# Retiming of the GpSimd output gathers and of one Vector finish step around the start of the attention phase

A Trainium2 kernel in raw Bass, reviewed for correctness before it was run.

## The reference

~~~python
import numpy as np
import jax
import jax.numpy as jnp
def _softmax(x, axis=-1):
    return jax.nn.softmax(x, axis=axis)
def _gelu(x):
    return jax.nn.gelu(x, approximate=True)
def _silu(x):
    return jax.nn.silu(x)
def _sigmoid(x):
    return jax.nn.sigmoid(x)
def _layernorm(x, axis=-1, eps=1e-05):
    m = jnp.mean(x, axis=axis, keepdims=True)
    v = jnp.var(x, axis=axis, keepdims=True)
    return (x - m) / jnp.sqrt(v + eps)
def _scatter_add(tgt, idx, src, axis=0):
    return tgt.at[idx].add(src)
def _segment_sum(src, seg, n):
    return jax.ops.segment_sum(src, seg, n)
kernel_name = 'mk_macaron_d1_jaxref_r8_0dc3fc'
def setup_inputs(seed: int=0):
    np.random.seed(seed)
    _w = jnp.asarray
    def _L0_attn_setup():
        import jax, jax.numpy as jnp
        import numpy as np
        HIDDEN = 128
        NUM_HEADS = 16
        HEAD_DIM = HIDDEN // NUM_HEADS
        WINDOW = 512
        def _sliding_window_mask(seq_len, window_size):
            return jnp.ones((seq_len, seq_len), dtype=jnp.float32)
        key = jax.random.key(seed)
        ks = jax.random.split(key, 5)
        B, S = (2, 256)
        hidden_states = jax.random.normal(ks[0], (B, S, HIDDEN), dtype=jnp.float32)
        scale = 1.0 / np.sqrt(HIDDEN)
        Wq = jax.random.normal(ks[1], (HIDDEN, HIDDEN), dtype=jnp.float32) * scale
        Wk = jax.random.normal(ks[2], (HIDDEN, HIDDEN), dtype=jnp.float32) * scale
        Wv = jax.random.normal(ks[3], (HIDDEN, HIDDEN), dtype=jnp.float32) * scale
        Wo = jax.random.normal(ks[4], (HIDDEN, HIDDEN), dtype=jnp.float32) * scale
        return {'hidden_states': hidden_states, 'Wq': Wq, 'Wk': Wk, 'Wv': Wv, 'Wo': Wo}
    _L0_attn_in = _L0_attn_setup()
    def _L0_ffn_setup():
        import jax, jax.numpy as jnp
        import numpy as np
        TOP_K = 2
        NUM_EXPERTS = 8
        DIM = 128
        HIDDEN = 352
        BS, SLEN = (2, 128)
        def _grouped_ffn(x, w1, w2, w3, counts):
            num_experts = w1.shape[0]
            ends = jnp.cumsum(counts)
            starts = ends - counts
            t = jnp.arange(x.shape[0])
            out = jnp.zeros((x.shape[0], w2.shape[-1]), x.dtype)
            for e in range(num_experts):
                m = ((t >= starts[e]) & (t < ends[e])).astype(x.dtype)[:, None]
                xe = x * m
                h = jax.nn.silu(xe @ w1[e]) * (xe @ w3[e])
                out = out + h @ w2[e] * m
            return out
        key = jax.random.key(seed)
        k = jax.random.split(key, 5)
        std = 0.02
        return {'x': jax.random.normal(k[0], (BS, SLEN, DIM), jnp.float32), 'gate_w': jax.random.normal(k[1], (NUM_EXPERTS, DIM), jnp.float32) * std, 'expert_bias': jnp.zeros((NUM_EXPERTS,), jnp.float32), 'w1': jax.random.normal(k[2], (NUM_EXPERTS, DIM, HIDDEN), jnp.float32) * std, 'w2': jax.random.normal(k[3], (NUM_EXPERTS, HIDDEN, DIM), jnp.float32) * std, 'w3': jax.random.normal(k[4], (NUM_EXPERTS, DIM, HIDDEN), jnp.float32) * std}
    _L0_ffn_in = _L0_ffn_setup()
    _d = {'L0_attn_hidden_states': _L0_attn_in['hidden_states'], 'L0_attn_Wq': _L0_attn_in['Wq'], 'L0_attn_Wk': _L0_attn_in['Wk'], 'L0_attn_Wv': _L0_attn_in['Wv'], 'L0_attn_Wo': _L0_attn_in['Wo'], 'L0_ffn_gate_w': _L0_ffn_in['gate_w'], 'L0_ffn_expert_bias': _L0_ffn_in['expert_bias'], 'L0_ffn_w1': _L0_ffn_in['w1'], 'L0_ffn_w2': _L0_ffn_in['w2'], 'L0_ffn_w3': _L0_ffn_in['w3']}
    _x0 = _d['L0_attn_hidden_states']
    _d['L0_attn_hidden_states'] = jax.random.normal(jax.random.fold_in(jax.random.key(seed), 1), (16, 256, 128), dtype=_x0.dtype)
    del _x0
    return _d
def reference(L0_attn_hidden_states, L0_attn_Wq, L0_attn_Wk, L0_attn_Wv, L0_attn_Wo, L0_ffn_gate_w, L0_ffn_expert_bias, L0_ffn_w1, L0_ffn_w2, L0_ffn_w3):
    def _L0_attn_ref(hidden_states, Wq, Wk, Wv, Wo):
        import jax, jax.numpy as jnp
        import numpy as np
        HIDDEN = 128
        NUM_HEADS = 16
        HEAD_DIM = HIDDEN // NUM_HEADS
        WINDOW = 512
        def _sliding_window_mask(seq_len, window_size):
            return jnp.ones((seq_len, seq_len), dtype=jnp.float32)
        B, S, H = hidden_states.shape
        nH, hd = (NUM_HEADS, HEAD_DIM)
        def proj(W):
            y = jnp.einsum('bsh,oh->bso', hidden_states, W)
            return y.reshape(B, S, nH, hd).transpose(0, 2, 1, 3)
        q, k, v = (proj(Wq), proj(Wk), proj(Wv))
        scores = jnp.einsum('bnsd,bntd->bnst', q, k) / np.sqrt(hd)
        mask = _sliding_window_mask(S, WINDOW)
        scores = jnp.where(mask == 0, -jnp.inf, scores)
        attn = jax.nn.softmax(scores, axis=-1)
        out = jnp.einsum('bnst,bntd->bnsd', attn, v)
        out = out.transpose(0, 2, 1, 3).reshape(B, S, H)
        return jnp.einsum('bsh,oh->bso', out, Wo)
    def _L0_ffn_ref(x, gate_w, expert_bias, w1, w2, w3):
        import jax, jax.numpy as jnp
        import numpy as np
        TOP_K = 2
        NUM_EXPERTS = 8
        DIM = 128
        HIDDEN = 352
        BS, SLEN = (2, 128)
        def _grouped_ffn(x, w1, w2, w3, counts):
            num_experts = w1.shape[0]
            ends = jnp.cumsum(counts)
            starts = ends - counts
            t = jnp.arange(x.shape[0])
            out = jnp.zeros((x.shape[0], w2.shape[-1]), x.dtype)
            for e in range(num_experts):
                m = ((t >= starts[e]) & (t < ends[e])).astype(x.dtype)[:, None]
                xe = x * m
                h = jax.nn.silu(xe @ w1[e]) * (xe @ w3[e])
                out = out + h @ w2[e] * m
            return out
        bs, slen, dim = x.shape
        num_experts = gate_w.shape[0]
        xf = x.reshape(bs * slen, dim)
        scores = jax.nn.softmax((xf @ gate_w.T).astype(jnp.float32), axis=-1)
        _, sel = jax.lax.top_k(scores + expert_bias, TOP_K)
        top_scores = jnp.take_along_axis(scores, sel, axis=1).reshape(-1)
        sel_flat = sel.reshape(-1)
        counts = jnp.zeros((num_experts,), jnp.int32).at[sel_flat].add(1)
        order = jnp.argsort(sel_flat, stable=True)
        top_scores_sorted = top_scores[order]
        token_idx = order // TOP_K
        routed = xf[token_idx] * top_scores_sorted[:, None].astype(xf.dtype)
        routed_out = _grouped_ffn(routed, w1, w2, w3, counts)
        out = jnp.zeros_like(xf).at[token_idx].add(routed_out)
        return out.reshape(bs, slen, dim)
    x = L0_attn_hidden_states
    x = x + 0.5 * _L0_ffn_ref(_layernorm(x, axis=-1), L0_ffn_gate_w, L0_ffn_expert_bias, L0_ffn_w1, L0_ffn_w2, L0_ffn_w3)
    x = x + _L0_attn_ref(_layernorm(x, axis=-1), L0_attn_Wq, L0_attn_Wk, L0_attn_Wv, L0_attn_Wo)
    x = x + 0.5 * _L0_ffn_ref(_layernorm(x, axis=-1), L0_ffn_gate_w, L0_ffn_expert_bias, L0_ffn_w1, L0_ffn_w2, L0_ffn_w3)
    return x
_drawn_inputs = setup_inputs
def setup_inputs(seed=0):
    import zlib
    import numpy as np
    out = dict(_drawn_inputs(seed))
    spreads = {'L0_ffn_expert_bias': (0.0, 0.8)}
    factors = {'L0_ffn_gate_w': 8.0, 'L0_ffn_w1': 8.0, 'L0_ffn_w2': 8.0, 'L0_ffn_w3': 8.0}
    for name, (base, spread) in spreads.items():
        noise = np.random.default_rng([zlib.crc32(name.encode()), seed]).standard_normal(out[name].shape)
        drawn = base * np.exp(spread * noise) if base else spread * noise
        out[name] = jnp.asarray(drawn.astype(out[name].dtype))
    for name, factor in factors.items():
        out[name] = (out[name] * factor).astype(out[name].dtype)
    return out
~~~

## The kernel before

This version passed the check below.

Parts that the change does not touch are left out, as marked.

~~~python
from contextlib import ExitStack
import concourse.bass as bass
import numpy as np
from concourse import mybir
P = 128
BATCH, SEQ, D = 16, 256, 128
HEADS, HD = 16, 8
PAIRS = HEADS // 2
EXPERTS, HIDDEN, TOP_K = 8, 352, 2
TILES = BATCH * SEQ // P
HALVES = 2
TH = TILES // HALVES
NB = BATCH // HALVES
NT = TOP_K * TH + EXPERTS - 1
NP = TOP_K * TH // 2
NS = EXPERTS - 1
NL = NP + NS
HC = -(-HIDDEN // P)
HT = HIDDEN - (HC - 1) * P
WROW = 2 * HIDDEN + HC * D
WRING = 4
LN_EPS = 1e-5
FAR = 1e30
TWO_ONES = float(np.uint32(0x3F803F80).view(np.float32))
RG = TH // 4
RING = 4
XR = 16
LEAD = 5
KT = TOP_K * TH
NTERM = 7
STACK = HD * NTERM
ROWS = 64
F32, BF16, I32 = mybir.dt.float32, mybir.dt.bfloat16, mybir.dt.int32
ALU, ACT, AX = mybir.AluOpType, mybir.ActivationFunctionType, mybir.AxisListType
C_ID, C_BEFORE, C_ONES = 0, P, 2 * P
C_REV = 3 * P
C_STEP = C_REV + EXPERTS
C_TILE = C_STEP + TH
C_SEG = C_TILE + NL
C_PART = C_SEG + EXPERTS * TH
C_TOK = C_PART + 1
C_IOTA = C_TOK + KT
C_END = C_IOTA + P
def constants():
# ... lines 45 to 52 left out
    c[:, C_SEG:C_PART] = np.tile(np.arange(TH) > 0, EXPERTS)
# ... lines 54 to 69 left out
def build(nc, x, xt, wq, wk, wv, wo, gate, bias, experts, consts, out):
    with ExitStack() as ctx:
        def sb(name, shape, dt=F32):
            return ctx.enter_context(nc.sbuf_tensor(name, shape, dt))
        def sem(name):
            return ctx.enter_context(nc.semaphore(name))
        X = sb("X", [P, TILES, D])
        CT = sb("CT", [P, C_END])
        WR = sb("WR", [P, WRING, WROW])
        GATE = sb("GATE", [P, EXPERTS])
        BIAS = sb("BIAS", [P, EXPERTS])
# ... lines 81 to 107 left out
        over = sb("over", [P, EXPERTS, TH])
        passed = sb("passed", [P, NL, EXPERTS])
        slot_f = sb("slot_f", [P, TOP_K, TH])
        slot = [sb(f"slot{h}", [P, TOP_K, TH], I32) for h in range(HALVES)]
        expert_f = sb("expert_f", [P, NL])
        expert = [sb(f"expert{h}", [P, NL], I32) for h in range(HALVES)]
        rows = sb("rows", [P, TOP_K, TH, D])
        pos, tile_of = sb("pos", [P, KT], I32), sb("tile_of", [P, KT], I32)
# ... lines 116 to 129 left out
        routed_rows = [nc.dram_tensor(f"routed_rows{h}", [TOP_K * TH * P, D], F32).ap() for h in range(HALVES)]
        slots_out = [nc.dram_tensor(f"slots_out{h}", [NT * P, D], F32).ap() for h in range(HALVES)]
        WQ, WK, WV, WO = (sb(n, [P, D]) for n in ("WQ", "WK", "WV", "WO"))
# ... lines 133 to 136 left out
        QS = [sb(f"QS{q}", [P, PAIRS, SEQ], BF16) for q in range(3)]
        KS = [sb(f"KS{q}", [P, PAIRS, SEQ], BF16) for q in range(3)]
        V1 = [sb(f"V1_{q}", [P, 2, HEADS, 32]) for q in range(4)]
        PT = sb("PT", [P, 4, 2, 2, SEQ])
# ... lines 141 to 146 left out
        scratch = nc.dram_tensor("stacks", [2, 2, 2, PAIRS, HD, NTERM, SEQ], BF16).ap()
        banks = ctx.enter_context(nc.psum_tensor("banks", [P, 8, 512], F32))
        PS = [banks[:, b, :] for b in range(8)]
        MAXIMA = (PS[3], PS[4], PS[7])
# ... lines 151 to 170 left out
        GC = 4
# ... lines 172 to 178 left out
        s_mrow = [sem(f"s_mrow{q}") for q in range(3)]
        s_s, s_max, s_nm, s_nmt, s_nmte = (sem(n) for n in ("s_s", "s_max", "s_nm", "s_nmt", "s_nmte"))
        s_sc, s_exp2, s_av, s_ove = (sem(n) for n in ("s_sc", "s_exp2", "s_av", "s_ove"))
        s_ot, s_on, s_ont, s_onte, s_proj, s_add = (sem(n) for n in ("s_ot", "s_on", "s_ont", "s_onte",
                                                                     "s_proj", "s_add"))
# ... lines 184 to 208 left out
        def norm_root(eng, n, h, t, rstd):
# ... lines 210 to 214 left out
            yield
        def finish(eng, n, h, *chunks):
            per = TH // GC
            for c in chunks:
# ... lines 219 to 235 left out
        def route_vector(eng, g, h):
# ... lines 237 to 340 left out
            for c in range(2):
# ... lines 342 to 352 left out
                yield
            for first, last, end in ((0, NP, last_pair), (NP, NL, last_single)):
                ne = [P, last - first, EXPERTS]
                link(eng, eng.tensor_tensor(passed[:, first:last, :],
# ... lines 357 to 382 left out
        def route_tensor(eng, g):
# ... lines 384 to 386 left out
            if g == 2:
                eng.wait_ge(s_max, 2 * PAIRS * BATCH)
            wait(eng, s_lge, min(g + 1, 2))
            wait(eng, s_lgread, 2 * g)
# ... lines 391 to 431 left out
        def load_of(i):
            g, j = i // NL, i % NL
            if j % 3 == 2:
                return g, NP + j // 3, 1, (2 * NP + j // 3) * P
# ... lines 436 to 441 left out
        def gathers_in(eng, g):
            h = g % HALVES
            eng.wait_ge(s_idx, g + 1)
            for c in range(RG):
                eng.wait_ge(s_xn[c], 16 * TOP_K * (g + 1))
            for i in range(g * NL, (g + 1) * NL):
                _, l, w, row = load_of(i)
                wait(eng, s_xt, i - XR + 1)
# ... lines 450 to 459 left out
        def gather_out(eng, g, n):
            h, t, k = g % HALVES, n // TOP_K, n % TOP_K
            if n == 0:
                eng.wait_ge(s_lg, 2)
                for r in range(RING):
                    eng.wait_ge(s_st[r], stored((g + 1) * NL - 1 - (((g + 1) * NL - 1 - r) % RING)))
            if n % (KT // GC) == 0:
                wait(eng, s_comb, GC * (g - 1) + n * GC // KT + 1)
# ... lines 468 to 503 left out
        def expert_tensor(eng, first, last, *sides, between=()):
# ... lines 505 to 531 left out
            def down(i):
# ... lines 533 to 536 left out
                for a in range(w):
                    for c in range(HC):
                        k = P if c < HC - 1 else HT
                        done = eng.matmul(PS[1][:, a * D:(a + 1) * D],
                                          hidT[0:k, i % 2, (c * w + a) * P:(c * w + a + 1) * P],
# ... lines 542 to 594 left out
        def maxima_of(n, u):
            m, pair = n + 1 + (u >= 3), (u + 5) % PAIRS
            return (m, pair) if 1 <= m < BATCH else None
        def turn_normed(eng, m, bank):
            for i in range(2):
# ... lines 600 to 638 left out
        def largest(eng, f):
            pair, e = f // 2 % PAIRS, f % 2
            eng.wait_ge(s_s, f + 1)
            eng.tensor_reduce(mx[:, :, e, pair], maxima_bank(f)[:, :].rearrange("p (q n) -> p q n", q=2),
                              AX.X, ALU.max).then_inc(s_max, 1)
        def maxima_bank(f):
            return PS[7] if f < 2 * PAIRS else MAXIMA[f % 3]
        def prologue_tensor(eng):
            for m in range(2):
                if m == 0:
                    eng.wait_ge(s_wa, 64)
                    eng.wait_ge(s_vzero, 14)
                    eng.wait_ge(s_lgread, 2 * HALVES)
                else:
                    eng.wait_ge(s_ve, m)
                eng.wait_ge(s_xa, 2 * (m + 1))
# ... lines 655 to 699 left out
        def attention_tensor(eng, side, ticks):
            for n in range(-1, BATCH + 1):
                ahead, nxt, now, done = (0 <= n + 3 < BATCH, 0 <= n + 1 < BATCH, 0 <= n < BATCH, 0 <= n - 1 < BATCH)
                for u in range(PAIRS):
                    if now and u == 0:
                        eng.wait_ge(s_mrow[n % 3], 32 * (n // 3 + 1))
                    for k in range(2):
                        largest = largest_scores(eng, maxima_of(n, u), k)
                        scores = head_scores(eng, n, u, k) if now else iter(())
                        for _ in range(2):
                            next(largest, None)
# ... lines 711 to 741 left out
                    if done and u in (4, 5):
                        qt = u - 4
                        eng.wait_ge(s_ove, 2 * n)
                        if u == 4:
                            eng.wait_ge(s_ve, min(n + 4, BATCH))
                            eng.wait_ge(s_nmte, min(n + 2, BATCH))
                            wait(eng, s_add, n - 1)
                        else:
                            eng.wait_ge(s_on, 2 * n - 1)
                        for c in range(HEADS // 4):
# ... lines 752 to 779 left out
        def largest_scores(eng, todo, e):
# ... lines 781 to 784 left out
            if pair % 4 == 0 and e == 0:
                eng.wait_ge(s_stack[q][pair // 4], 64 * (m // 3 + 1))
            wait(eng, s_max, f if f < 2 * PAIRS else max(f - 2, 2 * PAIRS))
            rows = slice(ROWS * e, ROWS * e + STACK)
            eng.matmul(maxima_bank(f)[:, 0:SEQ], QS[q][rows, pair, 0:P], KS[q][rows, pair, :], start=True, stop=True)
# ... lines 790 to 793 left out
        def head_scores(eng, n, u, k):
            e, q, f = 1 - k, n % 3, 2 * (PAIRS * n + u) + k
            wait(eng, s_exp2, f - 2)
            rows = slice(ROWS * e, ROWS * e + STACK + 2)
            eng.matmul(PS[f % 3][:, 0:SEQ], KS[q][rows, u, 0:P], QS[q][rows, u, :], start=True, stop=True)
# ... lines 799 to 802 left out
        def values(eng, n, g):
            eng.wait_ge(s_exp2, 2 * (PAIRS * n + 2 * g + 2))
            if g == 0:
                eng.wait_ge(s_ve, n + 1)
# ... lines 807 to 815 left out
        def attention_scalar(eng, side, ticks):
            for n in range(-1, BATCH + 1):
                ahead, nxt, now, done = (0 <= n + 3 < BATCH, 0 <= n + 1 < BATCH, 0 <= n < BATCH, 0 <= n - 1 < BATCH)
                for u in range(PAIRS):
                    if now:
                        wait(eng, s_av, PAIRS // 2 * n + u // 2 - 1)
                        for k in range(2):
                            f = 2 * (PAIRS * n + u) + k
                            eng.wait_ge(s_sc, f + 1)
                            eng.activation(PT[:, u % 4, 1 - k].rearrange("p t n -> p (t n)"), PS[f % 3], ACT.Exp,
                                           scale=scale).then_inc(s_exp2, 1)
                    if u == 1 and done:
                        read_values(eng, n - 1, 1)
                    if u == 5 and now:
                        read_values(eng, n, 0)
                    if u == 0 and ahead:
                        copy_turned(eng, n + 3, PS[6])
                    if u == 0 and n >= 2:
                        raw_turned(eng, n - 2)
                    if u == 1 and ahead:
                        split_high(eng, n + 3, PS[6])
                    if u == 2 and ahead:
                        split_middle(eng, n + 3)
                        copy_values(eng, n + 3, PS[6])
                    if u == 2 and n >= 2:
                        raw_read(eng, n - 2)
                    if u == 3 and nxt:
                        eng.wait_ge(s_nmt, n + 2)
                        if n >= 0:
                            eng.wait_ge(s_mrow[n % 3], 32 * (n // 3 + 1))
                        eng.copy(nmT[:], PS[6][0:4 * PAIRS, :].bitcast(BF16)[:, 0:SEQ]).then_inc(s_nmte, 1)
                    if u == 6 and done:
                        eng.wait_ge(s_ont, n)
                        wait(eng, s_proj, n - 1)
                        eng.copy(onT[:], PS[6][:, 0:SEQ]).then_inc(s_onte, 1)
                    advance(side, ticks, PAIRS * n + u)
        def raw_turned(eng, m):
            eng.wait_ge(s_rt, m + 1)
            eng.wait_ge(s_lg, m + 2)
            eng.copy(xrT[:], PS[6][:, SEQ:2 * SEQ]).then_inc(s_rte, 1)
        def raw_read(eng, m):
            eng.wait_ge(s_lg, m + 3)
            c = EXPERTS * (1 + 2 * m)
            eng.copy(raw[:, c:c + 2 * EXPERTS], PS[6][:, SEQ:SEQ + 2 * EXPERTS]).then_inc(s_lge, 1)
        def read_values(eng, n, i):
            eng.wait_ge(s_av, PAIRS // 2 * n + 2 * (i + 1))
            wait(eng, s_ot, 2 * n)
            eng.copy(oT[:, 2 * i:2 * i + 2, :].rearrange("p c n -> p (c n)"), PS[5][:, :]).then_inc(s_ove, 1)
        def normed_pair(eng, n):
            wait(eng, s_at, n)
            for i in range(2):
                t = 2 * n + i
                eng.tensor_scalar(xa[:, i, :], X[:, t, :], amean[:, t:t + 1], arstd[:, t:t + 1],
                                  ALU.subtract, ALU.mult).then_inc(s_xa, 1)
        def attention_vector(eng, *sides):
            normed_pair(eng, 2)
            for n in range(-1, BATCH + 1):
                ahead, nxt, now, done = (0 <= n + 3 < BATCH, 0 <= n + 1 < BATCH, 0 <= n < BATCH, 0 <= n - 1 < BATCH)
                for u in range(PAIRS):
                    if u == 2 and ahead:
                        split_rest(eng, n + 3, PS[6])
                    todo = maxima_of(n, u)
                    if todo is not None:
                        m, pair = todo
                        for e in range(2):
                            f = 2 * (PAIRS * m + pair) + e
                            if pair == 0 and e == 0:
                                wait(eng, s_nm, m)
                            largest(eng, f)
                    if u == 2 and ahead:
                        split_low(eng, n + 3)
                    if u == 2 and nxt:
                        eng.wait_ge(s_max, 2 * PAIRS * (n + 2))
                        wait(eng, s_nmt, n + 1)
                        m4 = mx[:].rearrange("p q e r -> p q (e r)")
                        n4 = nm[:].rearrange("p q (t m) -> p q t m", t=2)
                        link(eng, eng.tensor_scalar(n4[:, :, 0, :], m4, -1.0, None, ALU.mult))
                        eng.scalar_tensor_tensor(n4[:, :, 1, :], m4, -1.0, n4[:, :, 0, :], ALU.mult,
                                                 ALU.subtract).then_inc(s_nm, 1)
                    if u in (4, 5) and done:
                        qt = u - 4
                        eng.wait_ge(s_ot, 2 * n - 1 + qt)
                        sums = PS[6][:, :].rearrange("p (a c) -> p a c", c=32)
                        link(eng, eng.reciprocal(rsum[:, qt, :], sums[:, :, HD]))
                        wait(eng, s_ont, n - 1)
                        eng.tensor_tensor(on[:, qt, :].rearrange("p (a d) -> p a d", d=HD), sums[:, :, 0:HD],
                                          rsum[:, qt, :].unsqueeze(2).to_broadcast([P, HEADS, HD]),
                                          ALU.mult).then_inc(s_on, 1)
                    if u == 6 and 0 <= n + 4 < BATCH:
                        normed_pair(eng, n + 4)
                    if u == 7 and done:
                        eng.wait_ge(s_proj, n)
                        xb = X[:, 2 * n - 2:2 * n, :]
                        eng.tensor_tensor(xb, PS[6][:, 0:SEQ].rearrange("p (q n) -> p q n", q=2), xb,
                                          ALU.add).then_inc(s_add, 1)
                    aside(sides, PAIRS * n + u)
        def attention_sync(eng):
            for n in range(-1, BATCH):
                if 2 <= n + 2 < BATCH:
                    stack(eng, n + 2, 0)
                    stack(eng, n + 2, 1)
                if 0 <= n + 1 < BATCH:
                    m = n + 1
                    eng.wait_ge(s_nmte, m + 1)
                    for t in range(2):
                        eng.dma_start(QS[m % 3][STACK + t:STACK + t + ROWS + 1:ROWS],
                                      nmT[2 * PAIRS * t:2 * PAIRS * (t + 1), :]).then_inc(s_mrow[m % 3], 16)
                if n + 3 < BATCH:
                    split_out(eng, n + 3)
        def split_out(eng, m):
            w = m % 2
            eng.wait_ge(s_lo, m + 1)
            if m >= 2:
                for c in range(2):
                    eng.wait_ge(s_stack[(m - 2) % 3][c], 64 * ((m - 2) // 3 + 1))
            flat = scratch[w].rearrange("s e r d t n -> s (e r d) t n")
            for s, reps in ((0, 2), (1, 3)):
                parts = 6 // reps
                eng.dma_start(flat[s, :, 0:6, :].rearrange("c (a b) n -> c a (b n)", a=reps),
                              split[w][:, s, 0:parts, :].rearrange("c b n -> c (b n)").unsqueeze(1)
                              .to_broadcast([P, reps, parts * SEQ])).then_inc(s_wr[w], 16)
            eng.dma_start(flat[0, :, 6, :], split[w][:, 0, 0, :]).then_inc(s_wr[w], 16)
            eng.dma_start(flat[1, :, 6, :], split[w][:, 1, 2, :]).then_inc(s_wr[w], 16)
        def stack(eng, m, c):
            q, w = m % 3, m % 2
            eng.wait_ge(s_wr[w], 64 * (m // 2 + 1))
            wait(eng, s_sc, 2 * (PAIRS * (m - 3) + 4 * (c + 1)))
            pairs = slice(4 * c, 4 * c + 4)
            for e in range(2):
                for side, dst in ((0, QS[q]), (1, KS[q])):
                    eng.dma_start(dst[ROWS * e:ROWS * e + STACK, pairs, :],
                                  scratch[w, side, e, pairs].rearrange("r d t n -> (d t) r n"))\
                       .then_inc(s_stack[q][c], 16)
        def expert_gpsimd(eng, g, root, ahead, first, second, results, roots=()):
            ins, more, outs = gathers_in(eng, g), gathers_in(eng, g + 1), gathers_out(eng, g)
            for n in range(ahead):
                if n == 4:
                    root_gpsimd(eng, root, 1)
                next(ins)
            for j in range(2 * NL):
                wait(eng, s_xt, g * NL + j + 1)
                for load, n, c in roots:
                    if j == load:
                        root_gpsimd(eng, n, 0, tiles_of_chunks(c))
                for _ in range(first(j)):
                    next(ins, None)
                for _ in range(second(j)):
                    next(more, None)
                for _ in range(results(j)):
                    next(outs, None)
            for _ in more:
                pass
            return outs
        def spread(*parts):
            return lambda j: sum(counts[j % len(counts)] for start, end, *counts in parts if start <= j < end)
        VECTOR = (15, 0, 3, 3, 3, 15, 3, 3, 3, 2, 1, 1, 1, 19, 0, 1)
        SCALAR = (0, 17, 0, 0, 0, 0, 24, 3, 4, 3, 3, 4, 3, 3, 4, 2)
        TENSOR = (0, 0, 0, 0, 0, 39, 0, 0, 0, 0, 0, 33, 0, 2)
        AHEAD_TENSOR = 10 * (0,) + (1, 1, 0, 0, 0) + 8 * (1,)
        AHEAD_TENSOR_MID = 10 * (0,) + (1, 1, 1, 1, 0) + 8 * (1,)
        AHEAD_SCALAR = 10 * (0,) + (1, 1, 0, 0)
        AHEAD_SCALAR_MID = 10 * (0,) + (1, 1, 1, 1)
        AHEAD_VECTOR = 7 * (0,) + (2, 2, 3, 1, 1, 1, 1, 0) + 8 * (2,)
        FINISH_VECTOR = 18 * (0,) + (1, 1, 1, 1, 2)
        def in_loads(first, loads):
            return lambda i: int(first <= i < first + loads)
        def by_load(g, table):
            return lambda i: table[i - g * NL] if 0 <= i - g * NL < len(table) else 0
        def late(g, ticks, *loads):
            return lambda i: ticks * int(i - g * NL in loads)
        def in_attention(i):
            return 4 * int(i >= PAIRS * (BATCH - 2) + 2)
        def from_step(first):
            return lambda i: int(i >= first)
        @block.sync
        def _(sp):
            xv = x.rearrange("(t p) d -> p t d", p=P)
            for part, c in enumerate((slice(0, TH // 2), slice(TH // 2, TH))):
                sp.dma_start(X[:, c, :], xv[:, c, :]).then_inc(s_x[part], 16)
            sp.dma_start(CT[:], consts).then_inc(s_const, 16)
            sp.dma_start(BIAS[:], bias.partition_broadcast(P)).then_inc(s_const, 16)
            sp.dma_start(X[:, TH:TILES, :], xv[:, TH:TILES, :]).then_inc(s_x[2], 16)
            for w, a in ((WQ, wq), (WK, wk), (WV, wv), (WO, wo)):
                sp.dma_start(w[:], a).then_inc(s_wa, 16)
            for i in range(3, KT, 4):
                sp.wait_ge(s_xr, i + 1)
                rows_store(sp, 0, i)
            ov = out.rearrange("(t p) d -> p t d", p=P)
            expert_sync(sp, 0, HALVES * NL, (prologue_sync(sp), in_loads(NL + 14, 6), -1))
            attention_sync(sp)
            expert_sync(sp, HALVES * NL, 2 * HALVES * NL)
            for h in range(HALVES):
                for c in range(GC):
                    tiles = slice(h * TH + c * TH // GC, h * TH + (c + 1) * TH // GC)
                    sp.wait_ge(s_comb, GC * (HALVES + h) + c + 1)
                    sp.dma_start(ov[:, tiles, :], X[:, tiles, :]).then_inc(s_out, 16)
            sp.wait_ge(s_out, 16 * HALVES * GC)
        @block.gpsimd
        def _(pool):
            pool.memset(half_power[:], -0.5).then_inc(s_half, 1)
            pool.wait_ge(s_half, 1)
            for q in range(3):
                for e in range(2):
                    pool.memset(KS[q][ROWS * e + STACK // 32 * 32:ROWS * (e + 1)].rearrange("p r n -> p (r n)")
                                .bitcast(F32), TWO_ONES).then_inc(s_vzero, 1)
                    pool.wait_ge(s_vzero, 2 * q + e + 1)
            for q in range(4):
                pool.memset(V1[q][:, :, :, HD:32], 0.0).then_inc(s_vzero, 1)
            pool.wait_ge(s_vzero, 10)
            for q in range(4):
                pool.memset(V1[q][:, :, :, HD:HD + 1], 1.0).then_inc(s_vzero, 1)
            pool.wait_ge(s_vzero, 14)
            root_gpsimd(pool, 0, 0)
            outs = expert_gpsimd(pool, 0, 1, 12, spread((0, 14, 2)),
                                 spread((16, NL + 3, 2), (NL + 6, NL + 14, 1), (NL + 14, 2 * NL, 2)),
                                 spread((NL + 3, NL + 5, 3), (NL + 5, NL + 6, 2), (NL + 6, NL + 14, 1)),
                                 ((NL + 9, 2, 0), (2 * NL - 1, 3, 1)))
            for n in range(KT // 2, KT):
                wait(pool, s_max, n if n < 3 * KT // 4 else 2 * n - 3 * KT // 4)
                next(outs)
                if n == 3 * KT // 4 + 3:
                    root_gpsimd(pool, 4, 0, tiles_of_chunks(2))
            root_gpsimd(pool, 5, 0, tiles_of_chunks(3))
            outs = gathers_out(pool, 1)
            for n in range(KT):
                wait(pool, s_exp2, PAIRS * (n // (KT // 2)) * PAIRS + 2 * (n % (KT // 2)))
                next(outs)
                if n % (KT // 2) == KT // 2 - 1:
                    c = n // (KT // 2) * 2
                    root_gpsimd(pool, 6 + n // (KT // 2), 1, tiles_of_chunks(c, c + 1))
            root_gpsimd(pool, 8, 0)
            outs = expert_gpsimd(pool, 2, 9, 8, spread((0, 2, 3), (2, 15, 2)),
                                 spread((16, NL + 3, 3, 3, 2), (NL + 3, 2 * NL, 1)),
                                 spread((NL + 3, NL + 15, 1, 1, 2), (NL + 15, 2 * NL, 2)))
            for _ in outs:
                pass
            for _ in gathers_out(pool, 3):
                pass
        @block.scalar
        def _(act):
            turned_x = rows[:].rearrange("p k t d -> p (k t d)")
            half = TH * P
            act.dma_start(GATE[:], gate).then_inc(s_gate, 16)
            act.dma_start(turned_x[:, 0:half], xt[:, 0:half]).then_inc(s_xtr[0], 16)
            act.dma_start(turned_x[:, half:], xt[:, half:]).then_inc(s_xtr[1], 16)
            act.wait_ge(s_lg, 1)
            act.copy(raw[:, 0:EXPERTS * (TH + 1)], PS[7][:, 0:EXPERTS * (TH + 1)]).then_inc(s_lge, 1)
            side = route_scalar(act, 0)
            for _ in range(17):
                next(side)
            act.wait_ge(s_lg, 2)
            act.copy(raw[:, EXPERTS * (TH + 1):], PS[0][:, 0:EXPERTS * TH]).then_inc(s_lge, 1)
            for _ in side:
                pass
            ahead = prologue_scalar(act)
            expert_scalar(act, 0, HALVES * NL, (route_scalar(act, 1), by_load(0, SCALAR), NL - 2),
                          (ahead, by_load(1, AHEAD_SCALAR), -1), between=((ahead, by_load(1, AHEAD_SCALAR_MID), -1),))
            side = route_scalar(act, 2)
            attention_scalar(act, side, in_attention)
            raw_turned(act, BATCH - 1)
            raw_read(act, BATCH - 1)
            for _ in side:
                pass
            expert_scalar(act, HALVES * NL, 2 * HALVES * NL, (route_scalar(act, 3), by_load(2, SCALAR), 3 * NL - 2))
        @block.tensor
        def _(pe):
            pe.wait_ge(s_gate, 16)
            raw_logits(pe, 0, PS[7])
            raw_logits(pe, 1, PS[0])
            for _ in route_tensor(pe, 0):
                pass
            pe.wait_ge(s_lge, 2)
            ahead = prologue_tensor(pe)
            expert_tensor(pe, 0, HALVES * NL, (route_tensor(pe, 1), by_load(0, TENSOR), NL - 2),
                          (ahead, by_load(1, AHEAD_TENSOR), -1), between=((ahead, by_load(1, AHEAD_TENSOR_MID), -1),))
            for _ in ahead:
                pass
            pe.wait_ge(s_ye, HALVES * NL)
            side = route_tensor(pe, 2)
            attention_tensor(pe, side, in_attention)
            turn_raw(pe, BATCH - 1)
            gate_raw(pe, BATCH - 1)
            for _ in side:
                pass
            pe.wait_ge(s_exp2, 2 * PAIRS * BATCH)
            pe.wait_ge(s_ove, 2 * BATCH)
            pe.wait_ge(s_add, BATCH)
            pe.wait_ge(s_lge, BATCH + 2)
            expert_tensor(pe, HALVES * NL, 2 * HALVES * NL, (route_tensor(pe, 3), by_load(2, TENSOR), 3 * NL - 2))
        @block.vector
        def _(dve):
            side = route_norm(dve, 0, 0)
            for part in range(2):
                dve.wait_ge(s_x[part], 16)
                next(side)
                next(side)
            next(side)
            next(side)
            dve.wait_ge(s_const, 32)
            link(dve, dve.tensor_copy(identb[:], ident))
            link(dve, dve.tensor_copy(tokb[:], CT[:, C_TOK:C_IOTA]))
            link(dve, dve.tensor_copy(count[:], CT[:, C_IOTA:C_END].unsqueeze(2).to_broadcast([P, P, KT])))
            for _ in side:
                pass
            for _ in route_vector(dve, 0, 0):
                pass
            dve.wait_ge(s_x[2], 16)
            second = chained(route_norm(dve, 1, 1), route_vector(dve, 1, 1))
            for _ in range(7):
                next(second)
            ahead = chained(finish(dve, 2, 0, 0), prologue_vector(dve))
            done = finish(dve, 3, 0, 1)
            expert_vector(dve, 0, HALVES * NL,
                          (second, by_load(0, VECTOR), NL - 2),
                          (done, by_load(1, FINISH_VECTOR), -1), (ahead, by_load(1, AHEAD_VECTOR), -1))
            for _ in ahead:
                pass
            for _ in done:
                pass
            side = chained(route_norm(dve, 8, 0), route_vector(dve, 2, 0))
            attention_vector(dve, (finish(dve, 4, 0, 2), lambda i: 2 * int(2 <= i <= 4), 5),
                             (finish(dve, 5, 0, 3), from_step(PAIRS + 2), 2 * PAIRS + 5),
                             (finish(dve, 6, 1, 0, 1), from_step(2 * PAIRS + 7), 4 * PAIRS),
                             (finish(dve, 7, 1, 2, 3), from_step(6 * PAIRS + 7), 8 * PAIRS),
                             (side, in_attention, PAIRS * (BATCH + 1) - 1))
            for _ in side:
                pass
            dve.wait_ge(s_add, BATCH)
            second = chained(route_norm(dve, 9, 1), route_vector(dve, 3, 1))
            for _ in range(7):
                next(second)
            done = combine(dve, 2, 0)
            expert_vector(dve, HALVES * NL, 2 * HALVES * NL,
                          (second, by_load(2, VECTOR), 3 * NL - 2),
                          (done, late(3, 1, 12, 17, 22), -1))
            for _ in done:
                pass
            for _ in combine(dve, 3, 1):
                pass
def chained(*programs):
    for p in programs:
        yield from p
def kernel(L0_attn_hidden_states, L0_attn_Wq, L0_attn_Wk, L0_attn_Wv, L0_attn_Wo, L0_ffn_gate_w,
           L0_ffn_expert_bias, L0_ffn_w1, L0_ffn_w2, L0_ffn_w3):
    import concourse.bacc as bacc
    from concourse.bass_utils import run_bass_kernel_spmd
    def turned(w):
        return np.ascontiguousarray(np.asarray(w).T)
    def by_parity(w):
        w = np.asarray(w).reshape(PAIRS, 2, HD, D)
        return np.ascontiguousarray(w.transpose(3, 1, 0, 2).reshape(D, D))
    def by_expert(w1, w2, w3):
        w1, w2, w3 = (np.asarray(w) for w in (w1, w2, w3))
        rows = np.zeros((EXPERTS, P, WROW), np.float32)
        rows[:, :, 0:HIDDEN] = w1
        rows[:, :, HIDDEN:2 * HIDDEN] = w3
        for c in range(HC):
            part = w2[:, c * P:(c + 1) * P, :]
            rows[:, 0:part.shape[1], 2 * HIDDEN + c * D:2 * HIDDEN + (c + 1) * D] = part
        return rows
    arrays = {
        "x": np.ascontiguousarray(L0_attn_hidden_states).reshape(BATCH * SEQ, D),
        "xt": turned(np.asarray(L0_attn_hidden_states).reshape(BATCH * SEQ, D)),
        "wq": by_parity(L0_attn_Wq), "wk": by_parity(L0_attn_Wk),
        "wv": turned(L0_attn_Wv), "wo": turned(L0_attn_Wo),
        "gate": turned(L0_ffn_gate_w), "bias": np.ascontiguousarray(L0_ffn_expert_bias),
        "experts": by_expert(L0_ffn_w1, L0_ffn_w2, L0_ffn_w3), "consts": constants(),
    }
    nc = bacc.Bacc("TRN2", target_bir_lowering=False, num_devices=1)
    aps = {n: nc.dram_tensor(f"in_{n}", a.shape, mybir.dt.from_np(a.dtype), kind="ExternalInput").ap()
           for n, a in arrays.items()}
    out = nc.dram_tensor("out_0", [BATCH * SEQ, D], F32, kind="ExternalOutput").ap()
    build(nc, *aps.values(), out)
    r = run_bass_kernel_spmd(nc, [{f"in_{n}": a for n, a in arrays.items()}], core_ids=[0])
    return r.results[0]["out_0"].reshape(BATCH, SEQ, D)
~~~

## The change

The change moves when the gathers that bring expert results back into `rows` are issued. Six gathers of the first half move into the last three expert loads, where the input gathers of the second half have already run out. The other ten follow the attention's first maxima more closely. The first sixteen gathers of the second half are held back by 24 exponentials, and `finish(dve, 6, 1, 0, 1)` moves five steps later to match, so that GpSimd and Vector work spreads more evenly over the attention steps.

~~~diff
--- before.py
+++ after.py
@@ -1026,20 +1026,21 @@
                 pool.memset(V1[q][:, :, :, HD:HD + 1], 1.0).then_inc(s_vzero, 1)
             pool.wait_ge(s_vzero, 14)
             root_gpsimd(pool, 0, 0)
             outs = expert_gpsimd(pool, 0, 1, 12, spread((0, 14, 2)),
-                                 spread((16, NL + 3, 2), (NL + 6, NL + 14, 1), (NL + 14, 2 * NL, 2)),
-                                 spread((NL + 3, NL + 5, 3), (NL + 5, NL + 6, 2), (NL + 6, NL + 14, 1)),
+                                 spread((16, NL + 3, 2), (NL + 6, NL + 14, 1), (NL + 14, NL + 20, 2)),
+                                 spread((NL + 3, NL + 5, 3), (NL + 5, NL + 6, 2), (NL + 6, NL + 14, 1),
+                                        (NL + 20, 2 * NL, 2)),
                                  ((NL + 9, 2, 0), (2 * NL - 1, 3, 1)))
-            for n in range(KT // 2, KT):
-                wait(pool, s_max, n if n < 3 * KT // 4 else 2 * n - 3 * KT // 4)
+            for n in range(KT // 2 + 6, KT):
+                wait(pool, s_max, 2 * (n - KT // 2) + 4)
                 next(outs)
                 if n == 3 * KT // 4 + 3:
                     root_gpsimd(pool, 4, 0, tiles_of_chunks(2))
             root_gpsimd(pool, 5, 0, tiles_of_chunks(3))
             outs = gathers_out(pool, 1)
             for n in range(KT):
-                wait(pool, s_exp2, PAIRS * (n // (KT // 2)) * PAIRS + 2 * (n % (KT // 2)))
+                wait(pool, s_exp2, PAIRS * (3, PAIRS)[n // (KT // 2)] + 2 * (n % (KT // 2)))
                 next(outs)
                 if n % (KT // 2) == KT // 2 - 1:
                     c = n // (KT // 2) * 2
                     root_gpsimd(pool, 6 + n // (KT // 2), 1, tiles_of_chunks(c, c + 1))
@@ -1134,9 +1135,9 @@
                 pass
             side = chained(route_norm(dve, 8, 0), route_vector(dve, 2, 0))
             attention_vector(dve, (finish(dve, 4, 0, 2), lambda i: 2 * int(2 <= i <= 4), 5),
                              (finish(dve, 5, 0, 3), from_step(PAIRS + 2), 2 * PAIRS + 5),
-                             (finish(dve, 6, 1, 0, 1), from_step(2 * PAIRS + 7), 4 * PAIRS),
+                             (finish(dve, 6, 1, 0, 1), from_step(3 * PAIRS + 4), 4 * PAIRS + 5),
                              (finish(dve, 7, 1, 2, 3), from_step(6 * PAIRS + 7), 8 * PAIRS),
                              (side, in_attention, PAIRS * (BATCH + 1) - 1))
             for _ in side:
                 pass
~~~

## The check

The check is the build for the chip, then a run in the instruction-level simulator with its race detector on. The run must end, and the outputs must be finite and agree with the reference within bounds. The ways it can end:

A. it passes
B. a data race: two accesses to the same memory (SBUF, PSUM or DRAM) that nothing orders, a PSUM bank conflict among them
C. a semaphore race: a wait that different increments can meet, or an increment or clear that is not ordered with a wait and can change what the wait sees
D. deadlock or hang: instructions wait on each other for ever, whether the build finds the cycle, the simulator stops, or the run times out
E. NaN or inf turns up in an output or on the way
F. wrong values: finite, but they differ from the reference by more than the check allows
G. a read of memory that was never written or still holds another tile's data, or an access out of bounds
H. the build refuses the kernel: no space, an operand or instruction that the hardware rules do not allow, or a check of the builder such as low-precision accumulation
I. the chip stops the program with an error

## The review, before the run

Constants: NL = 23, KT = 32, GC = 4, PAIRS = 8. A chunk is 8 gathers, 4 tiles or 2 batches.

**Generator counts.**
- Input gathers of the second half need 2·16 + 7 = 39 steps.
- `second` now gives 20 (loads 16–25), 8 (29–36) and 12 (37–42). That is 40, enough by load 42, and `for _ in more` drains any rest. The old table also ran dry at load 42.
- `results` gives 6 + 2 + 8 = 16 by load 36, then 6 in loads 43–45, so 22. The loop `range(KT // 2 + 6, KT)` adds 10, which makes 32. No gather is lost or doubled.

**`rows` written earlier by gathers 16–21.**
- These no longer sit behind `s_max` >= 16. The last earlier readers of `rows` at these tiles are Tensor's `raw_logits` matmuls, which read the turned input. The second half's row stores do not read `rows`; `gathers_in` waits for them through all four `s_xn[c]` when it starts at load 16, before any output gather.
- `slots_out[0]` is covered by the `s_st` waits at `n == 0`, which cover all loads of the half. The `s_lg` wait there covers the turned input.
- The `s_comb` targets for g = 0 are zero or negative, so they hold nothing back.
- Gathers 0–15 already ran in the expert phase under these same guards. `s_max` ordered nothing about `rows`.

**Overlap with `finish(dve, 3, 0, 1)`.**
- Gathers 16–19 are now issued before root 3, so they can run beside the combine of chunk 1.
- They write chunk 2's tiles. The old order likewise issued chunk 1's gathers (loads 29–36) around the combine of chunk 0. Neither a buffer nor a completion semaphore shared between neighbouring chunks would have survived that. The bodies of `finish` and of the gather's increment are not shown, so this rests on the earlier pass.

**GpSimd waits on `s_max`.**
- Gathers 22–31 wait for 16, 18, …, 34. The prologue gives 16, step −5 gives 18, step −1 gives 26 and step 3 gives 34.
- Gather 27 waits for 26, then root 4 waits for `finish(4)`, which runs at steps 2–5 and needs only gathers 16–23. Those need at most 18, so there is no cycle.
- Gathers 28–31 follow root 4. `finish(5)` starts at step 10.

**Second half, gathers 0–15.**
- They wait for `s_exp2` 24, 26, …, 54. For gathers 16–31 the value stays 64–94.
- `rows` reuse is still held by `s_comb` >= 1 to 4, which finishes 2–5 raise.

**`finish(6)` at step 28 against gather 15.**
- This is the doubtful place. Vector may block in `finish(6)` until gather 15 lands, and gather 15 needs 54 exponentials.
- At step 28 (n = 3, u = 4) Vector first passes `eng.wait_ge(s_ot, 2 * n - 1 + qt)`. Tensor issues that work after the scores of the same step, f = 56 and 57. `head_scores` waits for `s_exp2` >= f − 2, so 55 is already reached.
- Root 6 follows gather 15 and needs only `finish(6)`'s statistics. No cycle.

**Deadline of `finish(6)`.**
- Its tiles are batches 8–11. `normed_pair(eng, n + 4)` reaches batch 8 at n = 4, u = 6, which is step 38.
- The new limit is 4·8 + 5 = 37, one step before. `finish(4)` (5 against 6) and `finish(5)` (21 against 22) keep the same margin.
- Steps 28–37 are ten, as 23–32 were. There is no overlap with `finish(5)`, which ends at 21, or `finish(7)`, which starts at 55.
- Gathers 16–31 follow root 6. The last needs 94 exponentials, about step 46, before step 55.

**Safe by inspection.** Root order 0–9 is unchanged. `s_max` has Vector as its one source and `s_exp2` has Scalar. `slot[0]` and `slot[1]` are rewritten only by later routing. Shapes, PSUM use and arithmetic are untouched.

**Least trust:** the tight pairing of gather 15, root 6 and `finish(6)` before step 38.

Chances: A 93%, B 2%, C 1%, D 2%, E 0.3%, F 1%, G 0.4%, H 0.2%, I 0.1%.

Forecast: A.

## The result

The version passed the check. It also gave the right result on a Trainium2 chip.

## An earlier try

An earlier version of this change deadlocked:

~~~text
DeadlockException: Deadlock detected!
simulate(): machine quiescent with 17 timeline(s) still parked — deadlock:
  core 0 I-11625: parked on SemWait { wait: SyncWait { sync_type: semaphore, id: 112, ant_name: Some("s_pow"), wait_mode: sem_ge_imm, wait_value: Some(5), wait_reg: None }, receive_overhead_ns: 7 }
  core 0 I-11627: parked on DeviceAcquire { device: Engine { engine: DVE, component: WAIT_STAGE }, role: OTHER, parts: DeviceParts { mask: 65535, mode: 0 } }
  core 0 I-11629: parked on DeviceAcquire { device: Engine { engine: DVE, component: WAIT_STAGE }, role: OTHER, parts: DeviceParts { mask: 65535, mode: 0 } }
  core 0 I-11631: parked on DeviceAcquire { device: Engine { engine: DVE, component: WAIT_STAGE }, role: OTHER, parts: DeviceParts { mask: 65535, mode: 0 } }
  core 0 I-2511: parked on SemWait { wait: SyncWait { sync_type: semaphore, id: 198, ant_name: Some("s_max"), wait_mode: sem_ge_imm, wait_value: Some(38), wait_reg: None }, receive_overhead_ns: 8 }
  core 0 I-3903: parked on SemWait { wait: SyncWait { sync_type: semaphore, id: 202, ant_name: Some("s_sc"), wait_mode: sem_ge_imm, wait_value: Some(14), wait_reg: None }, receive_overhead_ns: 8 }
[cut]
~~~

From that version to this one:

~~~diff
--- before.py
+++ after.py
@@ -1026,19 +1026,19 @@
                 pool.memset(V1[q][:, :, :, HD:HD + 1], 1.0).then_inc(s_vzero, 1)
             pool.wait_ge(s_vzero, 14)
             root_gpsimd(pool, 0, 0)
             outs = expert_gpsimd(pool, 0, 1, 12, spread((0, 14, 2)),
                                  spread((16, NL + 3, 2), (NL + 6, NL + 14, 1), (NL + 14, NL + 20, 2)),
                                  spread((NL + 3, NL + 5, 3), (NL + 5, NL + 6, 2), (NL + 6, NL + 14, 1),
                                         (NL + 20, 2 * NL, 2)),
                                  ((NL + 9, 2, 0), (2 * NL - 1, 3, 1)))
             for n in range(KT // 2 + 6, KT):
-                wait(pool, s_max, 2 * (n - PAIRS))
+                wait(pool, s_max, 2 * (n - KT // 2) + 4)
                 next(outs)
                 if n == 3 * KT // 4 + 3:
                     root_gpsimd(pool, 4, 0, tiles_of_chunks(2))
             root_gpsimd(pool, 5, 0, tiles_of_chunks(3))
             outs = gathers_out(pool, 1)
             for n in range(KT):
                 wait(pool, s_exp2, PAIRS * (3, PAIRS)[n // (KT // 2)] + 2 * (n % (KT // 2)))
                 next(outs)
                 if n % (KT // 2) == KT // 2 - 1:
~~~

## Which parts matter

Each of these was run through the same check:

- the change without its part at lines 1030 to 1034 (from `spread((16, NL + 3, 2), (NL + 6, NL + 14, 1), (NL + 14, 2 * NL, 2)),`) of the kernel before: passed the check
- the change without its part at lines 1041 to 1041 (from `wait(pool, s_exp2, PAIRS * (n // (KT // 2)) * PAIRS + 2 * (n % (KT // `) of the kernel before: passed the check
- the change without its part at lines 1138 to 1138 (from `(finish(dve, 6, 1, 0, 1), from_step(2 * PAIRS + 7), 4 * PAIRS),`) of the kernel before: passed the check

## Why

**The decisive place: gather 27, root 4 and `finish(dve, 4, 0, 2)`.** The earlier try differs from this version in one line only. It had `wait(pool, s_max, 2 * (n - PAIRS))` where this version has `2 * (n - KT // 2) + 4`. It deadlocked, and this one passed.

In GpSimd's code order, gather 27 waits on `s_max` and is followed by `root_gpsimd(pool, 4, 0, tiles_of_chunks(2))`. In Vector's code order, each attention step that has maxima does its two `largest` reductions before `aside(sides, PAIRS * n + u)`, which comes last.

The prologue leaves `s_max` at 16. `maxima_of` starts at step −5, and each step adds 2. So `s_max` is 26 after step −1, 32 after step 2, 36 after step 4 and 38 after step 5.

`finish(4)` is advanced in steps 2 to 4 and has limit 5. In the earlier try:

- Gather 27 waited for 2·(27 − 8) = 38, and the listing shows a wait on `s_max` for 38.
- A wait on `s_pow` for 5 is listed, with DVE instructions queued. Read as the fifth root, that is root 4, behind gather 27.
- `s_sc` is waited for at 14, so Scalar is at f = 13, in step 6. Tensor's maximum just before that score is f = 39, which waits for `s_max` >= 37. The f = 38 maximum had needed 36.

These fit one state: `s_max` is 36, and Vector is stopped in `finish(4)` at the end of step 4. Vector waits for root 4, which stands behind GpSimd's wait for 38. GpSimd waits for the reductions of Vector's step 5, which stand behind the stopped `finish(4)`.

Now gather 27 waits for 2·11 + 4 = 26. That is posted in step −1, before `finish(4)` starts at step 2. Gathers 28 to 31 wait for 28 to 34, behind root 4, and `finish(5)` starts only at step 10.

**Gather 15, root 6 and `finish(dve, 6, 1, 0, 1)`.** Gather 15 waits for 8·3 + 2·15 = 54 exponentials. `finish(6)` starts at step 28. There Vector first passes `eng.wait_ge(s_ot, 2 * n - 1 + qt)`, for work that Tensor issues after scores 56 and 57, and score 57 needed 55 exponentials. The wait for 54 is therefore already met. The new limit 37 is one step before step 38, where `normed_pair(eng, n + 4)` reads batch 8.

**The moved gathers.** Loads 26 to 36 step the output generator 6 + 2 + 8 = 16 times and loads 43 to 45 six times. `range(KT // 2 + 6, KT)` adds 10, which makes 32. Changing only the table would make `next(outs)` run past the end while the program is built. Changing only the range would leave six gathers unissued. Neither was run. `for _ in more` drains whatever input gathers the shorter table leaves.

**Parts left out.** The kernel passed with the first-half part undone, with the `s_exp2` part undone, and with the `finish(6)` part undone. So no part is needed to make another one pass. In particular, the later start of `finish(6)` was not required for termination.

**Not settled.** The bodies of `finish`, `norm_root` and `root_gpsimd` are printed in part or not at all, and the listing is cut and names no engine for the `s_max`, `s_sc` and `s_pow` waits. The tick at which `finish(4)` asks for `s_pow` is inferred. By that inference a target up to 36 for gather 27 would not have closed this cycle. The earlier kernel's 30 passed with its other timings, and other values were not run.

## On a chip

This version gave the right result on a Trainium2 chip. A simulator pass alone leaves the real landing times of the gathers open: the Trainium skill's page "SBUF — State Buffer" says that descriptor generation for GpSimd-issued DMAs is locked out while Vector runs a two-port mode. Going by the waits that are printed, such shifts should move time only, since order rests on the semaphore waits.

## The review in hindsight

The forecast was right. The step that decided it was the count of `s_max` by attention step: "step −1 gives 26", set beside gather 27's wait for 26 and `finish(4)` at steps 2–5. The earlier try shows that this is the count on which the result turns.

One argument was weaker than its conclusion. The review wrote that `finish(4)` "needs only gathers 16–23. Those need at most 18, so there is no cycle." In the earlier try gathers 22 and 23 waited for 28 and 30, posted by steps 0 and 1, so the same argument would have cleared the version that deadlocked. The edge that matters is the return one: Vector waits for root 4, and root 4 stands behind gather 27. The wait itself is in lines left out, but the review reasoned along an edge in the same direction, from Vector to GpSimd's queue, for `finish(6)` and gather 15.

"Least trust" went to that later pair and its deadline. Undoing either the `s_exp2` part or the `finish(6)` part still passed, and the only failure shown was at gather 27.

## What to carry to other kernels

When work on one in-order engine is paced by another engine's progress counter, find what stands behind each wait in that queue, not only what the wait guards. If the counting engine later waits for something that stands behind that wait in the queue, the target must be no more than the count it will have posted before it stops there. Count both sides step by step: in the earlier try the target was 38 and the counts shown fit a stop at 36, while 26 passed. When items move from a later loop into an earlier table, add up the steps of both against the generator's length.
